# A change to a kernel

A Trainium2 kernel in Tile. Each change is traced through the code before it is run; then its result is given, and at the end why.

## The inputs

From the reference program:

~~~python
kernel_name = 'mk_macaron_d2_jaxref_r8_d034b1'
~~~

The reference program's inputs, by name, type and shape:

~~~text
L0_attn_x: float32 [8, 256, 128]
L0_attn_Wqkv: float32 [384, 128]
L0_attn_Wproj: float32 [128, 128]
L0_attn_bproj: float32 [128]
L0_ffn_norm_g: float32 [128]
L0_ffn_norm_b: float32 [128]
L0_ffn_slot_g: float32 [128]
L0_ffn_slot_b: float32 [128]
L0_ffn_scale: float32 [1]
L0_ffn_slot_embeds: float32 [16, 64, 128]
L0_ffn_Wg: float32 [16, 128, 256]
L0_ffn_bg: float32 [16, 256]
L0_ffn_Wu: float32 [16, 128, 256]
L0_ffn_bu: float32 [16, 256]
L0_ffn_Wd: float32 [16, 256, 128]
L0_ffn_bd: float32 [16, 128]
L1_attn_Wq: float32 [128, 128]
L1_attn_Wk: float32 [128, 128]
L1_attn_Wv: float32 [128, 128]
L1_attn_Wo: float32 [128, 128]
L1_attn_bo: float32 [128]
L1_attn_proj: float32 [16, 32, 8]
L1_ffn_w1_w: float32 [512, 128]
L1_ffn_w1_s: float32 [512]
L1_ffn_w2_w: float32 [512, 128]
L1_ffn_w2_s: float32 [512]
L1_ffn_h1_w: float32 [512, 512]
L1_ffn_h1_s: float32 [512]
L1_ffn_h2_w: float32 [512, 512]
L1_ffn_h2_s: float32 [512]
L1_ffn_w3_w: float32 [128, 512]
L1_ffn_w3_s: float32 [128]
~~~

## The kernel

This version passes the check below. Lines that stand in the diff are not repeated here, as marked.

~~~python
from contextlib import ExitStack
import concourse.bass as bass
import concourse.tile as tile
from concourse import mybir
from concourse.bass import ts
from concourse.masks import make_identity
from concourse._compat import with_exitstack
F32 = mybir.dt.float32
AF = mybir.ActivationFunctionType
ALU = mybir.AluOpType
AX = mybir.AxisListType
P = 128
@with_exitstack
# ... lines 14 to 49 stand in the diff
        if turn[0] % 2:
            nc.vector.tensor_copy(dst, src)
        else:
            nc.scalar.copy(dst, src)
    def load(name, shape, src=None, eng=nc.sync):
# ... lines 55 to 85 stand in the diff
    w1 = load("w1T", [P, NH])
    w2w = load("w2T", [P, NH])
    s1 = load("s1", [P, NO])
# ... lines 89 to 97 stand in the diff
    wv = load("WvT", [P, D])
    wo = load("WoT", [P, D])
    bo = load("bo", [P, D], i["bo"].partition_broadcast(P))
    proj = load("projT", [P, M])
    ident = const.tile([P, P], F32, tag="ident", name="ident")
    make_identity(nc, ident)
    def block_mask(n, value, name):
        w = P // n
        t = const.tile([P, n], F32, tag=name, name=name)
        nc.gpsimd.memset(t, value)
        nc.gpsimd.affine_select(
            out=t, in_=t, compare_op=ALU.is_ge, fill=0.0, base=0,
            pattern=[[-w, n]], channel_multiplier=1,
        )
        nc.gpsimd.affine_select(
            out=t, in_=t, compare_op=ALU.is_ge, fill=0.0, base=w - 1,
            pattern=[[w, n]], channel_multiplier=-1,
        )
        return t
    m16 = block_mask(H, 1.0, "m16")
# ... lines 118 to 164 stand in the diff
        proj.unsqueeze(1).to_broadcast([P, H, M]),
# ... lines 166 to 175 stand in the diff
            got = front(n)
            if before is not None:
# ... lines 178 to 521 stand in the diff
    from concourse.bass_utils import run_bass_kernel_spmd
    def get(name):
        return np.asarray(inputs[name])
    def columns(a):
# ... lines 526 to 540 stand in the diff
        **{k + "T": get("L1_attn_" + k).T for k in ("Wq", "Wk", "Wv", "Wo")},
        "bo": get("L1_attn_bo"),
        "projT": get("L1_attn_proj").transpose(0, 2, 1).reshape(P, -1),
        **{k + "T": get(f"L1_ffn_{k}_w").T for k in ("w1", "w2", "h1", "h2", "w3")},
        "s1": columns(get("L1_ffn_w1_s")),
        "s2": columns(get("L1_ffn_w2_s")),
        "hs1": columns(get("L1_ffn_h1_s")),
        "hs2": columns(get("L1_ffn_h2_s")),
        "s3": get("L1_ffn_w3_s"),
    }
    nc = bacc.Bacc("TRN2", target_bir_lowering=False, num_devices=1)
    arrays, aps = {}, {}
    for name, a in laid.items():
        a = np.ascontiguousarray(a)
        arrays[f"in_{name}"] = a
        aps[name] = nc.dram_tensor(
            f"in_{name}", a.shape, mybir.dt.from_np(a.dtype), kind="ExternalInput"
        ).ap()
    out = nc.dram_tensor("out_0", (8, 256, 128), F32, kind="ExternalOutput").ap()
    with tile.TileContext(nc) as tc:
        macaron_kernel(tc, aps, out)
    return run_bass_kernel_spmd(nc, [arrays], core_ids=[0]).results[0]["out_0"]
~~~

## The check

Each version is built for the chip and then run in the instruction-level simulator with its race detector on. The run must end, and the outputs must be finite and agree with the reference within bounds. A version can fail by a data race, a semaphore race, a deadlock, NaN or inf, wrong values, a read of memory that it has not written, or a refusal by the build. The simulator fills memory that was never written with NaN and refuses most reads of bytes that still belong to an earlier tile. Tile gives a tile its slot at its first write; tiles of one tag take their slots in the order in which the code first writes them, while other ready work may be reordered; a deadlock over slots is found when the kernel is built. The race detector takes semaphore waits and drains, with what follows from them, as order. Queue order serves between TensorE's matmuls and transposes, except in the row-tile case below; on another engine it does not order a compute instruction's write after an earlier compute instruction's read, whatever the distance. It also counts as data races, when nothing orders them, two engines on one PSUM bank and 32-partition quadrant, reads included; two matmuls from different row tiles of one tiling mode into one bank and quadrant; and two Pool instructions in which different Q7 cores both read or both write the same 16 partitions, the cores being counted from each operand's start partition. A wait on an engine's compute instruction covers its earlier compute instructions. Most reads of SBUF or PSUM bytes last written under another tensor's name are refused, padding included.

## Change 1, to the kernel above

~~~diff
--- before.py
+++ after.py
@@ -14,36 +14,36 @@
 def macaron_kernel(ctx: ExitStack, tc: tile.TileContext, i: dict, out: bass.AP):
     nc = tc.nc
     B, N, D = out.shape
-    G, BG = 2, 4
     TT = N // P
-    NT = BG * TT
+    NT = B * TT
     E, S, F = 16, 64, 256
     NS = E * S
     NJ = NS // P
     H, DK, M = 16, 8, 32
     NH = 512
     NO = NH // P
+    S1 = S + 1
+    NB = B // 2
     const = ctx.enter_context(tc.tile_pool(name="const", bufs=1))
-    xp = ctx.enter_context(tc.tile_pool(name="xp", bufs=1))
-    yp = ctx.enter_context(tc.tile_pool(name="yp", bufs=2))
+    yp = ctx.enter_context(tc.tile_pool(name="yp", bufs=5))
     ytp = ctx.enter_context(tc.tile_pool(name="ytp", bufs=3))
     b16 = ctx.enter_context(tc.tile_pool(name="b16", bufs=1))
-    b8 = ctx.enter_context(tc.tile_pool(name="b8", bufs=4))
-    w4 = ctx.enter_context(tc.tile_pool(name="w4", bufs=7))
-    w2 = ctx.enter_context(tc.tile_pool(name="w2", bufs=4))
+    b8 = ctx.enter_context(tc.tile_pool(name="b8", bufs=8))
+    w4 = ctx.enter_context(tc.tile_pool(name="w4", bufs=6))
+    wep = ctx.enter_context(tc.tile_pool(name="wep", bufs=3))
     sm = ctx.enter_context(tc.tile_pool(name="sm", bufs=4))
     psa = ctx.enter_context(tc.tile_pool(name="psa", bufs=3, space=bass.MemoryType.PSUM))
     psb = ctx.enter_context(tc.tile_pool(name="psb", bufs=2, space=bass.MemoryType.PSUM))
-    def pa(shape):
-        return psa.tile(shape, F32, tag="a", name="pa")
-    def pb(shape):
-        return psb.tile(shape, F32, tag="b", name="pb")
-    def t4(shape):
-        return w4.tile(shape, F32, tag="w4", name="t4")
-    def t2(shape):
-        return w2.tile(shape, F32, tag="w2", name="t2")
-    def t8(shape):
-        return b8.tile(shape, F32, tag="b8", name="t8")
+    def pa(shape, name="pa"):
+        return psa.tile(shape, F32, tag="a", name=name)
+    def pb(shape, name="pb"):
+        return psb.tile(shape, F32, tag="b", name=name)
+    def t4(shape, name="t4"):
+        return w4.tile(shape, F32, tag="w4", name=name)
+    def t8(shape, name="t8"):
+        return b8.tile(shape, F32, tag="b8", name=name)
+    def small(shape, name, bufs=None):
+        return sm.tile(shape, F32, tag=name, name=name, bufs=bufs)
     turn = [0]
     def evacuate(dst, src):
         turn[0] += 1
@@ -55,31 +55,23 @@
         t = const.tile(shape, F32, tag=name, name=name)
         eng.dma_start(t, i[name] if src is None else src)
         return t
-    xs = [xp.tile([P, NT, D], F32, tag=f"x{g}", name=f"x{g}") for g in range(G)]
+    x = const.tile([P, NT, D], F32, tag="x", name="x")
     xin = i["L0_attn_x"].rearrange("b (p t) d -> p b t d", t=TT)
     xout = out.rearrange("b (p t) d -> p b t d", t=TT)
-    def x_of(g):
-        return xs[g].rearrange("p (b t) d -> p b t d", t=TT)
-    nc.sync.dma_start(x_of(0), xin[:, 0:BG])
-    se_raw = t4([P, NJ, D])
+    def x_of(b, n=1):
+        return x[:, b * TT : (b + n) * TT, :].rearrange("p (b t) d -> p b t d", t=TT)
+    for q in range(4):
+        nc.sync.dma_start(x_of(2 * q, 2), xin[:, 2 * q : 2 * q + 2])
+    se_raw = t4([P, NJ, D], "se_raw")
     nc.scalar.dma_start(se_raw, i["slot_embeds"].rearrange("(j p) d -> p j d", p=P))
-    ng = load("norm_g", [P, 1])
-    nb = load("norm_b", [P, 1])
-    sg = load("slot_g", [P, 1])
-    sb = load("slot_b", [P, 1])
-    sc = load("scale", [P, 1], i["scale"].partition_broadcast(P))
-    nc.sync.dma_start(x_of(1), xin[:, BG : 2 * BG])
-    wg = const.tile([P, E, F], F32, tag="wg", name="wg")
-    wu = const.tile([P, E, F], F32, tag="wu", name="wu")
-    wd = const.tile([P, E, 2, D], F32, tag="wd", name="wd")
-    bg = load("bg", [P, E, 2], eng=nc.scalar)
-    bu = load("bu", [P, E, 2], eng=nc.scalar)
-    bd = load("bd", [P, E], eng=nc.scalar)
-    for q in range(4):
-        e4 = slice(4 * q, 4 * q + 4)
-        nc.sync.dma_start(wg[:, e4, :], i["Wg"][e4].rearrange("e d f -> d e f"))
-        nc.gpsimd.dma_start(wu[:, e4, :], i["Wu"][e4].rearrange("e d f -> d e f"))
-        nc.sync.dma_start(wd[:, e4], i["Wd"][e4].rearrange("e (c p) o -> p e c o", p=P))
+    sg = load("slot_g", [P, 1], eng=nc.scalar)
+    sb = load("slot_b", [P, 1], eng=nc.scalar)
+    sc = load("scale", [P, 1], i["scale"].partition_broadcast(P), eng=nc.scalar)
+    ng = load("norm_g", [P, 1], eng=nc.scalar)
+    nb = load("norm_b", [P, 1], eng=nc.scalar)
+    bg = load("bg", [P, E, 2], eng=nc.gpsimd)
+    bu = load("bu", [P, E, 2], eng=nc.gpsimd)
+    bd = load("bd", [P, E, D], i["bd"].partition_broadcast(P), eng=nc.gpsimd)
     wqkv = load("WqkvT", [P, 3 * D])
     wproj = load("WprojT", [P, D])
     bproj = load("bproj", [P, D], i["bproj"].partition_broadcast(P))
@@ -89,9 +81,7 @@
     s2 = load("s2", [P, NO])
     hs1 = load("hs1", [P, NO])
     hs2 = load("hs2", [P, NO])
-    h1w = load("h1T", [P, NO, NH], i["h1T"].rearrange("(k p) o -> p k o", p=P))
-    h2w = load("h2T", [P, NO, NH], i["h2T"].rearrange("(k p) o -> p k o", p=P))
-    w3 = load("w3T", [P, NO, D], i["w3T"].rearrange("(k p) o -> p k o", p=P))
+    w3s = load("w3T", [P, NO, D], i["w3T"].rearrange("(k p) o -> p k o", p=P))
     s3 = load("s3", [P, D], i["s3"].partition_broadcast(P))
     wq = load("WqT", [P, D])
     wk = load("WkT", [P, D])
@@ -118,47 +108,52 @@
     half16 = block_mask(H, 0.5, "half16")
     m4 = block_mask(4, 1.0, "m4")
     EPS = 1e-5
-    eps = const.tile([P, 1], F32, tag="eps", name="eps")
-    nc.gpsimd.memset(eps, EPS)
-    eps2 = const.tile([P, 1], F32, tag="eps2", name="eps2")
-    nc.gpsimd.memset(eps2, EPS * EPS)
-    def normalize(y, x, twice):
-        mv = sm.tile([P, NT, 2], F32, tag="mv", name="mv")
-        for t in range(NT):
-            st = sm.tile([P, 6], F32, tag="st", name="st")
+    power = const.tile([P, NJ], F32, tag="power", name="power")
+    nc.gpsimd.memset(power, -0.5)
+    def normalize(y, x, n, twice):
+        mv = small([P, n, 2], "mv")
+        for t in range(n):
+            st = small([P, 6], "st")
             nc.vector.bn_stats(st, x[:, t, :])
             nc.vector.bn_aggr(mv[:, t, :], st)
-        sd = sm.tile([P, NT], F32, tag="sd", name="sd")
-        if twice:
-            nc.scalar.activation(sd, mv[:, :, 1], AF.Sqrt, bias=eps2, scale=1.0 + EPS)
-        else:
-            nc.scalar.activation(sd, mv[:, :, 1], AF.Sqrt, bias=eps, scale=1.0)
-        rs = sm.tile([P, NT], F32, tag="rs", name="rs")
-        nc.vector.reciprocal(rs, sd)
-        for t in range(NT):
-            nc.vector.tensor_scalar(
+        rs = small([P, n], "rs")
+        nc.gpsimd.tensor_scalar(
+            rs, mv[:, :, 1], 1.0 + EPS if twice else 1.0, EPS * EPS if twice else EPS,
+            ALU.mult, ALU.add,
+        )
+        nc.gpsimd.tensor_tensor(rs, rs, power[:, 0:n], ALU.pow)
+        for t in range(n):
+            nc.gpsimd.tensor_scalar(
                 y[:, t, :], x[:, t, :], mv[:, t, 0:1], rs[:, t : t + 1], ALU.subtract, ALU.mult
             )
-    def transposed(y, half, finish):
-        pt = pb([P, 4, P])
-        for t in range(4):
-            nc.tensor.transpose(pt[:, t, :], y[:, 4 * half + t, :], ident)
-        yt = ytp.tile([P, 512], F32, tag="yt", name="yt")
+    def norm(tiles, twice):
+        n = len(tiles)
+        y = yp.tile([P, n, D], F32, tag="y", name="y")
+        normalize(y, x[:, tiles[0] : tiles[0] + n, :], n, twice)
+        return y
+    def transposed(y, n, finish):
+        pt = pb([P, n, P], "pty")
+        for t in range(n):
+            nc.tensor.transpose(pt[:, t, :], y[:, t, :], ident)
+        yt = ytp.tile([P, n * P], F32, tag="yt", name="yt")
         finish(yt, pt.rearrange("p t c -> p (t c)"))
         return yt
     gs = const.tile([P, 1], F32, tag="gs", name="gs")
     bs = const.tile([P, 1], F32, tag="bs", name="bs")
     nc.vector.tensor_mul(gs, sg, sc)
     nc.vector.tensor_mul(bs, sb, sc)
-    se_n = t4([P, NJ, D])
-    normalize(se_n, se_raw, False)
-    seT = const.tile([P, NS], F32, tag="seT", name="seT")
-    pse = pa([P, NJ, P])
+    se_n = t4([P, NJ, D], "se_n")
+    normalize(se_n, se_raw, NJ, False)
+    seT = [const.tile([P, NJ, 2, S], F32, tag=f"seT{k}", name=f"seT{k}") for k in range(2)]
+    pse = pa([P, NJ, P], "pse")
     for j in range(NJ):
         nc.tensor.transpose(pse[:, j, :], se_n[:, j, :], ident)
     nc.vector.tensor_scalar(
-        seT, pse.rearrange("p j c -> p (j c)"), gs, bs, ALU.mult, ALU.add
+        seT[0].rearrange("p j k s -> p (j k s)"), pse.rearrange("p j c -> p (j c)"),
+        gs, bs, ALU.mult, ALU.add,
     )
+    for k in range(2):
+        nc.gpsimd.tensor_copy(seT[1][:, :, k, :], seT[0][:, :, 1 - k, :])
     pbd = const.tile([P, H, M], F32, tag="pbd", name="pbd")
     nc.gpsimd.tensor_tensor(
         pbd,
@@ -166,10 +161,8 @@
         m16.unsqueeze(2).to_broadcast([P, H, M]),
         ALU.mult,
     )
-    s3h = const.tile([P, D], F32, tag="s3h", name="s3h")
-    nc.gpsimd.tensor_scalar(s3h, s3, 0.5, None, ALU.mult)
-    w3s = const.tile([P, NO, D], F32, tag="w3s", name="w3s")
-    nc.gpsimd.tensor_tensor(w3s, w3, s3h.unsqueeze(1).to_broadcast([P, NO, D]), ALU.mult)
+    nc.gpsimd.tensor_scalar(s3, s3, 0.5, None, ALU.mult)
+    nc.gpsimd.tensor_tensor(w3s, w3s, s3.unsqueeze(1).to_broadcast([P, NO, D]), ALU.mult)
     def pipelined(items, front, back):
         before = None
         for n in items:
@@ -178,344 +171,361 @@
                 back(*before)
             before = (n, got)
         back(*before)
-    def moe(g, y):
-        x = xs[g]
+    def dispatch(b, y, slots):
         def affine(dst, src):
             nc.vector.tensor_scalar(dst, src, ng, nb, ALU.mult, ALU.add)
-        yt = [transposed(y, half, affine) for half in range(2)]
-        slots = b16.tile([P, NJ, BG, 2, S], F32, tag="slots", name="slots")
-        comb = [t8([P, NJ, N]) for _ in range(BG)]
-        rsum = sm.tile([P, NT], F32, tag="rsum", name="rsum", bufs=2)
-        ssum = sm.tile([P, NT], F32, tag="ssum", name="ssum", bufs=2)
-        def keys(b):
-            return yt[b // 2][:, (b % 2) * N : (b % 2 + 1) * N]
-        def combine_front(b, t):
-            pl = pa([P, NS])
-            for h in range(2):
-                nc.tensor.matmul(
-                    pl[:, ts(h, 512)], keys(b)[:, ts(t, P)], seT[:, ts(h, 512)],
-                    start=True, stop=True,
-                )
-            mx = sm.tile([P, 1], F32, tag="mx", name="mx")
+        yt = transposed(y, TT, affine)
+        se = seT[b % 2].rearrange("p j k s -> p j (k s)")
+        comb = t8([P, NJ, N], "comb")
+        for h in range(2):
+            pl = pa([P, 4, N], "pl")
+            for j in range(4):
+                nc.tensor.matmul(pl[:, j, :], se[:, 4 * h + j, :], yt, start=True, stop=True)
+            raw = comb[:, 4 * h : 4 * h + 4, :]
+            nc.scalar.copy(raw, pl)
+            mx = small([P, 4], "mx")
             nc.vector.tensor_reduce(mx, pl, AX.X, ALU.max, negate=True)
-            ex = t4([P, NS])
-            n = b * TT + t
-            nc.scalar.activation(ex, pl, AF.Exp, bias=mx, accum_out=ssum[:, n : n + 1])
-            return ex
-        def combine_back(b, t, ex):
-            pt = pa([P, NJ, P])
-            for j in range(NJ):
-                nc.tensor.transpose(pt[:, j, :], ex[:, ts(j, P)], ident)
-            for h in range(2):
-                evacuate(comb[b][:, ts(h, 4), ts(t, P)], pt[:, ts(h, 4), :])
-        def dispatch_front(b, h):
-            pl = pa([P, 4, N])
-            for j in range(4):
-                nc.tensor.matmul(
-                    pl[:, j, :], seT[:, ts(4 * h + j, P)], keys(b), start=True, stop=True
-                )
-            mx = sm.tile([P, 4], F32, tag="mx4", name="mx4")
-            nc.vector.tensor_reduce(mx, pl, AX.X, ALU.max, negate=True)
-            ex = t4([P, 4, N])
-            su = sm.tile([P, 4], F32, tag="su4", name="su4")
+            ex = t4([P, 4, N], "ex")
+            su = small([P, 4], "su")
             for j in range(4):
                 nc.scalar.activation(
-                    ex[:, j, :], pl[:, j, :], AF.Exp,
+                    ex[:, j, :], raw[:, j, :], AF.Exp,
                     bias=mx[:, j : j + 1], accum_out=su[:, j : j + 1],
                 )
-            rs = sm.tile([P, 4], F32, tag="rs4", name="rs4")
+            rs = small([P, 4], "rsu")
             nc.vector.reciprocal(rs, su)
             nc.gpsimd.tensor_tensor(ex, ex, rs.unsqueeze(2).to_broadcast([P, 4, N]), ALU.mult)
-            return ex
-        def dispatch_back(b, h, ex):
-            pt = pa([P, TT, 4, P])
+            pt = pa([P, TT, 4, P], "pt")
+            dm = t4([P, TT, 4 * P], "dm")
             for t in range(TT):
                 for j in range(4):
                     nc.tensor.transpose(pt[:, t, j, :], ex[:, j, ts(t, P)], ident)
-            dm = t4([P, TT, 4 * P])
+                evacuate(dm[:, t, :], pt[:, t].rearrange("p j c -> p (j c)"))
+            po = pb([P, 4, 2, S], "pos")
             for t in range(TT):
-                evacuate(dm[:, t, :], pt[:, t].rearrange("p j c -> p (j c)"))
-            po = pb([P, 4, P])
-            for t in range(TT):
-                nc.tensor.matmul(
-                    po.rearrange("p j s -> p (j s)"), y[:, b * TT + t, :], dm[:, t, :],
+                nc.tensor.matmul(
+                    po.rearrange("p j k s -> p (j k s)"), y[:, t, :], dm[:, t, :],
                     start=(t == 0), stop=(t == TT - 1),
                 )
+            blocks = slice(1, 3) if b % 2 else slice(0, 4, 3)
             nc.vector.tensor_scalar(
-                slots[:, 4 * h : 4 * h + 4, b].rearrange("p j k s -> p j (k s)"), po, ng, nb,
-                ALU.mult, ALU.add,
-            )
-        steps = []
-        for b in range(BG):
-            for k in range(2):
-                steps += [(dispatch_front, dispatch_back, b, k), (combine_front, combine_back, b, k)]
-        pipelined(steps, lambda s: s[0](*s[2:]), lambda s, ex: s[1](*s[2:], ex))
-        nc.vector.reciprocal(rsum, ssum)
-        nc.vector.tensor_scalar_mul(rsum, rsum, 0.5)
-        def expert_front(e):
-            pe = pa([P, 2, 2, BG * S])
-            rhs = slots[:, e // 2, :, e % 2, :]
-            for k, w in enumerate((wg, wu)):
+                slots[:, 4 * h : 4 * h + 4, b // 2, blocks, 0:S], po, ng, nb, ALU.mult, ALU.add
+            )
+        pm = small([P, N], "pm", bufs=2)
+        nc.vector.tensor_reduce(pm, comb.rearrange("p j n -> p n j"), AX.X, ALU.max)
+        pt = pb([P, TT, P], "ptm")
+        for t in range(TT):
+            nc.tensor.transpose(pt[:, t, :], pm[:, ts(t, P)], ident)
+        mn = small([P, TT], "mn")
+        nc.vector.tensor_reduce(mn, pt, AX.X, ALU.max)
+        pbc = pb([P, N], "pbc")
+        for t in range(TT):
+            nc.tensor.matmul(
+                pbc[:, ts(t, P)], mn[:, t : t + 1].to_broadcast([P, P]), ident,
+                start=True, stop=True,
+            )
+        mb = small([P, N], "mb", bufs=2)
+        nc.scalar.copy(mb, pbc)
+        for h in range(2):
+            raw = comb[:, 4 * h : 4 * h + 4, :]
+            nc.gpsimd.tensor_tensor(
+                raw, raw, mb.unsqueeze(1).to_broadcast([P, 4, N]), ALU.subtract
+            )
+            nc.scalar.activation(raw, raw, AF.Exp)
+        return comb
+    def experts(slots):
+        eo = slots.rearrange("p j a k s -> p j (a k s)").rearrange(
+            "p j (b n) -> p j b n", n=2 * S1
+        )
+        def front(e):
+            we = wep.tile([P, 6 * P], F32, tag="we", name="we")
+            nc.sync.dma_start(we, i["We"][e])
+            rhs = slots[:, e // 2, :, e % 2 :: 2, 0:S]
+            ht = t4([P, 2, B * S], "ht")
+            for c in range(2):
+                pe = pa([P, 2, B * S], "pe")
+                for k in range(2):
+                    nc.tensor.matmul(
+                        pe[:, k, :], we[:, ts(2 * k + c, P)], rhs, start=True, stop=True
+                    )
+                ga = w4.tile([P, B * S], F32, tag="ga", name="ga", bufs=3)
+                nc.scalar.activation(ga, pe[:, 0, :], AF.Gelu, bias=bg[:, e, c : c + 1])
+                nc.vector.scalar_tensor_tensor(
+                    ht[:, c, :], pe[:, 1, :], bu[:, e, c : c + 1], ga, ALU.add, ALU.mult
+                )
+            return we, ht
+        def back(e, got):
+            we, ht = got
+            j, k = e // 2, e % 2
+            po = pb([P, NB, P], "poe")
+            for q in range(NB):
                 for c in range(2):
                     nc.tensor.matmul(
-                        pe[:, k, c, :], w[:, e, ts(c, P)], rhs, start=True, stop=True
+                        po[:, q, :], ht[:, c, ts(q, P)], we[:, ts(4 + c, P)],
+                        start=(c == 0), stop=(c == 1),
                     )
-            ga = t2([P, 2, BG * S])
-            ht = t2([P, 2, BG * S])
-            for c in range(2):
-                nc.scalar.activation(ga[:, c, :], pe[:, 0, c, :], AF.Gelu, bias=bg[:, e, c : c + 1])
-                nc.vector.scalar_tensor_tensor(
-                    ht[:, c, :], pe[:, 1, c, :], bu[:, e, c : c + 1], ga[:, c, :], ALU.add, ALU.mult
-                )
-            return ht
-        def expert_back(e, ht):
-            po = pb([P, BG * S])
-            for c in range(2):
-                nc.tensor.matmul(po, wd[:, e, c, :], ht[:, c, :], start=(c == 0), stop=(c == 1))
-            nc.vector.tensor_scalar(
-                slots[:, e // 2, :, e % 2, :], po.rearrange("p (b s) -> p b s", b=BG),
-                bd[:, e : e + 1], None, ALU.add,
-            )
-        pipelined(range(E), expert_front, expert_back)
-        def out_front(b):
-            pt = pa([P, NJ, P])
+            for u in range(2):
+                rows = slice(u * S, (u + 1) * S)
+                nc.vector.tensor_tensor(
+                    eo[rows, j, (u ^ k) :: 2, 0:D], po[rows],
+                    bd[rows, e, :].unsqueeze(1).to_broadcast([S, NB, D]), ALU.add,
+                )
+            if k:
+                nc.gpsimd.memset(eo[:, j, :, D : D + 1], 2.0)
+        pipelined(range(E), front, back)
+        return eo
+    def combine(b, comb, eo):
+        po = pb([P, TT, 256], "poc")
+        for t in range(TT):
             for j in range(NJ):
-                nc.tensor.transpose(
-                    pt[:, j, :], slots[:, j, b].rearrange("p k s -> p (k s)"), ident
-                )
-            eo = t4([P, NJ, D])
-            for h in range(2):
-                evacuate(eo[:, ts(h, 4), :], pt[:, ts(h, 4), :])
-            return eo
-        def out_back(b, eo):
-            for t in range(TT):
-                n = b * TT + t
-                po = pb([P, D])
-                for j in range(NJ):
-                    nc.tensor.matmul(
-                        po, comb[b][:, j, ts(t, P)], eo[:, j, :],
-                        start=(j == 0), stop=(j == NJ - 1),
-                    )
-                nc.vector.scalar_tensor_tensor(
-                    x[:, n, :], po, rsum[:, n : n + 1], x[:, n, :], ALU.mult, ALU.add
-                )
-        pipelined(range(BG), out_front, out_back)
-    def plus_bias(x, bias):
-        nc.gpsimd.tensor_tensor(x, x, bias.unsqueeze(1).to_broadcast([P, NT, D]), ALU.add)
-    def project(x, b, ot, w):
-        po = pb([P, TT, D])
+                nc.tensor.matmul(
+                    po[:, t, 0 : D + 1], comb[:, j, ts(t, P)], eo[:, j, b, 0 : D + 1],
+                    start=(j == 0), stop=(j == NJ - 1),
+                )
+        rc = small([P, TT], "rc")
+        nc.vector.reciprocal(rc, po[:, :, D])
+        for t in range(TT):
+            n = b * TT + t
+            nc.vector.scalar_tensor_tensor(
+                x[:, n, :], po[:, t, 0:D], rc[:, t : t + 1], x[:, n, :], ALU.mult, ALU.add
+            )
+    def tiles(b, n=1):
+        return list(range(b * TT, (b + n) * TT))
+    def plus_bias(b, bias):
+        xb = x[:, ts(b, TT), :]
+        nc.gpsimd.tensor_tensor(xb, xb, bias.unsqueeze(1).to_broadcast([P, TT, D]), ALU.add)
+    def project(b, ot, w):
+        po = pb([P, TT, D], "pop")
         for t in range(TT):
             nc.tensor.matmul(po[:, t, :], ot[:, ts(t, P)], w, start=True, stop=True)
         xb = x[:, ts(b, TT), :]
         nc.vector.tensor_tensor(xb, po, xb, ALU.add)
-    def linear_attention(g, y):
-        x = xs[g]
-        yt = [transposed(y, half, evacuate) for half in range(2)]
-        plus_bias(x, bproj)
-        def features(b):
-            keys = yt[b // 2][:, (b % 2) * N : (b % 2 + 1) * N]
-            pq = pa([P, 2, 512])
-            kv = pq[:, 0, :].rearrange("p (k t c) -> p k t c", k=2, t=TT)
+    def linear_front(b, y):
+        yt = transposed(y, TT, evacuate)
+        plus_bias(b, bproj)
+        pq = pa([P, 2, 512], "pq")
+        kv = pq[:, 0, :].rearrange("p (k t c) -> p k t c", k=2, t=TT)
+        for t in range(TT):
+            nc.tensor.matmul(
+                kv[:, :, t, :], yt[:, ts(t, P)], wqkv[:, D : 3 * D], start=True, stop=True
+            )
+        nc.tensor.matmul(pq[:, 1, 0:N], wqkv[:, 0:D], yt, start=True, stop=True)
+        kq = t4([P, 2, 2, N], "kq")
+        nc.vector.tensor_scalar(kq[:, :, 1, :], pq[:, :, 0:N], 0.0, None, ALU.min)
+        nc.scalar.activation(kq[:, :, 1, :], kq[:, :, 1, :], AF.Exp)
+        nc.vector.scalar_tensor_tensor(
+            kq[:, :, 0, :], pq[:, :, 0:N], 0.0, kq[:, :, 1, :], ALU.max, ALU.add
+        )
+        v1 = small([P, TT, D + 1], "vl", bufs=2)
+        nc.scalar.copy(v1[:, :, 0:D], kv[:, 1])
+        nc.gpsimd.memset(v1[:, :, D : D + 1], 1.0)
+        return kq, v1
+    def linear_back(b, got):
+        kq, v1 = got
+        pk = pb([P, D + 1], "pk")
+        for t in range(TT):
+            nc.tensor.matmul(
+                pk, kq[:, 0, 0, ts(t, P)], v1[:, t, :], start=(t == 0), stop=(t == TT - 1)
+            )
+        kv = small([P, D + H], "kvl", bufs=2)
+        nc.vector.tensor_tensor(
+            kv[:, 0:D].rearrange("p (h d) -> p h d", h=H),
+            pk[:, 0:D].rearrange("p (h d) -> p h d", h=H),
+            m16.unsqueeze(2).to_broadcast([P, H, DK]), ALU.mult,
+        )
+        nc.vector.tensor_scalar(kv[:, D : D + H], m16, pk[:, D : D + 1], None, ALU.mult)
+        po = pb([P, TT, 256], "pol")
+        for t in range(TT):
+            nc.tensor.matmul(
+                po[:, t, 0 : D + H], kq[:, 1, 0, ts(t, P)], kv, start=True, stop=True
+            )
+        project(b, divided(po, D, H, 1e-6), wproj)
+    def divided(po, at, n, eps):
+        rd = small([P, TT, n], "rd")
+        nc.vector.tensor_scalar(rd, po[:, :, at : at + n], eps, None, ALU.add)
+        nc.vector.reciprocal(rd, rd)
+        oh = small([P, TT, D], "oh", bufs=2)
+        nc.vector.tensor_tensor(
+            oh.rearrange("p t (h d) -> p t h d", h=n),
+            po[:, :, 0:D].rearrange("p t (h d) -> p t h d", h=n),
+            rd.unsqueeze(3).to_broadcast([P, TT, n, D // n]), ALU.mult,
+        )
+        pt = pb([P, TT, P], "pto")
+        for t in range(TT):
+            nc.tensor.transpose(pt[:, t, :], oh[:, t, :], ident)
+        ot = small([P, N], "ot", bufs=2)
+        evacuate(ot, pt.rearrange("p t c -> p (t c)"))
+        return ot
+    def glu_in(y):
+        yt = transposed(y, 4, evacuate)
+        h0 = t8([P, NO, 512], "h0")
+        for o in range(NO):
+            ph = pa([P, 2, 512], "ph")
+            nc.tensor.matmul(ph[:, 0, :], w1[:, ts(o, P)], yt, start=True, stop=True)
+            nc.tensor.matmul(ph[:, 1, :], w2w[:, ts(o, P)], yt, start=True, stop=True)
+            si = w4.tile([P, 512], F32, tag="ga", name="si", bufs=3)
+            nc.scalar.activation(si, ph[:, 0, :], AF.Silu, scale=s1[:, o : o + 1])
+            nc.vector.scalar_tensor_tensor(
+                h0[:, o, :], ph[:, 1, :], s2[:, o : o + 1], si, ALU.mult, ALU.mult
+            )
+        return h0
+    def hidden(h, w, s):
+        to = t8([P, NO, 512], "h")
+        for o in range(NO):
+            ph = pa([P, 512], "ph1")
+            for c in range(NO):
+                nc.tensor.matmul(
+                    ph, w[:, c, ts(o, P)], h[:, c, :], start=(c == 0), stop=(c == NO - 1)
+                )
+            nc.scalar.activation(to[:, o, :], ph, AF.Gelu, scale=s[:, o : o + 1])
+        return to
+    def glu_out(k, h):
+        po = pb([P, 4, D], "pog")
+        for t in range(4):
+            for c in range(NO):
+                nc.tensor.matmul(
+                    po[:, t, :], h[:, c, ts(t, P)], w3s[:, c, :],
+                    start=(c == 0), stop=(c == NO - 1),
+                )
+        xk = x[:, 4 * k : 4 * k + 4, :]
+        nc.vector.tensor_tensor(xk, po, xk, ALU.add)
+    def favor_front(b, y):
+        yt = transposed(y, TT, evacuate)
+        plus_bias(b, bo)
+        pq = pa([P, 2, 2, N], "pq")
+        nc.tensor.matmul(pq[:, 0, 0, :], wq, yt, start=True, stop=True)
+        nc.tensor.matmul(pq[:, 0, 1, :], wk, yt, start=True, stop=True)
+        for t in range(TT):
+            nc.tensor.matmul(
+                pq[:, 1, 0, ts(t, P)], yt[:, ts(t, P)], wv, start=True, stop=True
+            )
+        qk = t4([P, 2, 2, N], "qk")
+        nc.scalar.activation(qk[:, 0], pq[:, 0], AF.Copy, scale=DK ** -0.5)
+        nc.gpsimd.tensor_tensor(qk[:, 1], qk[:, 0], qk[:, 0], ALU.mult)
+        v1 = small([P, TT, 4, M + 1], "v1", bufs=2)
+        for t in range(TT):
+            nc.vector.tensor_copy(
+                v1[:, t, :, 0:M], pq[:, 1, 0, ts(t, P)].rearrange("p (c d) -> p c d", c=4)
+            )
+        nc.gpsimd.memset(v1[:, :, :, M : M + 1], 1.0)
+        phi = [t4([P, TT, 512], "phi") for _ in range(2)]
+        for k in (1, 0):
             for t in range(TT):
-                nc.tensor.matmul(
-                    kv[:, :, t, :], keys[:, ts(t, P)], wqkv[:, D : 3 * D], start=True, stop=True
-                )
-            nc.tensor.matmul(pq[:, 1, 0:N], wqkv[:, 0:D], keys, start=True, stop=True)
-            kq = t4([P, 2, 512])
-            low = t2([P, 2, N])
-            nc.vector.tensor_scalar(low, pq[:, :, 0:N], 0.0, None, ALU.min)
-            nc.scalar.activation(low, low, AF.Exp)
-            nc.vector.scalar_tensor_tensor(
-                kq[:, :, 0:N], pq[:, :, 0:N], 0.0, low, ALU.max, ALU.add
-            )
-            v1 = sm.tile([P, TT, D + 1], F32, tag="v1", name="v1")
-            nc.scalar.copy(v1[:, :, 0:D], kv[:, 1])
-            nc.gpsimd.memset(v1[:, :, D : D + 1], 1.0)
-            return kq, v1
-        def sums(b, kq, v1):
-            pk = pb([P, D + 1])
+                pw = pa([P, 2, 512], "pw")
+                nc.tensor.matmul(
+                    pw[:, 0, :], qk[:, 0, k, ts(t, P)], pbd.rearrange("p h m -> p (h m)"),
+                    start=True, stop=True,
+                )
+                nc.tensor.matmul(
+                    pw[:, 1, 0:H], qk[:, 1, k, ts(t, P)], half16, start=True, stop=True
+                )
+                xw = pw[:, 0, :].rearrange("p (h m) -> p h m", h=H)
+                mx = small([P, H], "mx16")
+                nc.vector.tensor_reduce(mx, xw, AX.X, ALU.max)
+                nc.vector.tensor_tensor(mx, pw[:, 1, 0:H], mx, ALU.add)
+                u = phi[k][:, t, :]
+                nc.vector.tensor_tensor(
+                    u.rearrange("p (h m) -> p h m", h=H), xw,
+                    mx.unsqueeze(2).to_broadcast([P, H, M]), ALU.subtract,
+                )
+                nc.scalar.activation(u, u, AF.Exp)
+                nc.gpsimd.tensor_scalar(u, u, 1e-6, None, ALU.add)
+        return v1, phi
+    def favor_back(b, got):
+        v1, phi = got
+        pk = pb([P, 4, M + 1], "pkf")
+        for c in range(4):
             for t in range(TT):
                 nc.tensor.matmul(
-                    pk, kq[:, 0, ts(t, P)], v1[:, t, :], start=(t == 0), stop=(t == TT - 1)
-                )
-            m = m16.unsqueeze(2).to_broadcast([P, H, DK])
-            nc.vector.tensor_tensor(
-                kq[:, 0, N : N + D].rearrange("p (h d) -> p h d", h=H),
-                pk[:, 0:D].rearrange("p (h d) -> p h d", h=H), m, ALU.mult,
-            )
-            nc.vector.tensor_scalar(
-                kq[:, 0, N + D : N + 2 * D].rearrange("p (h d) -> p h d", h=H),
-                m, pk[:, D : D + 1], None, ALU.mult,
-            )
-        def divide(b, kq):
-            pn = pb([P, 2, N])
-            for k in range(2):
-                nc.tensor.matmul(
-                    pn[:, k, :], kq[:, 0, N + k * D : N + (k + 1) * D], kq[:, 1, 0:N],
-                    start=True, stop=True,
-                )
-            den = t2([P, N])
-            nc.vector.tensor_scalar(den, pn[:, 1, :], 1e-6, None, ALU.add)
-            nc.vector.reciprocal(den, den)
-            nc.vector.tensor_tensor(kq[:, 1, N : 2 * N], pn[:, 0, :], den, ALU.mult)
-        got = [features(b) for b in range(BG)]
-        for b in range(BG):
-            sums(b, *got[b])
-        for b in range(BG):
-            divide(b, got[b][0])
-        for b in range(BG):
-            project(x, b, got[b][0][:, 1, N : 2 * N], wproj)
-    def glu(g, y):
-        x = xs[g]
-        yt = [transposed(y, half, evacuate) for half in range(2)]
-        h0 = [t8([P, NO, 512]) for _ in range(2)]
-        for k in range(2):
-            for o in range(NO):
-                ph = pa([P, 2, 512])
-                nc.tensor.matmul(ph[:, 0, :], w1[:, ts(o, P)], yt[k], start=True, stop=True)
-                nc.tensor.matmul(ph[:, 1, :], w2w[:, ts(o, P)], yt[k], start=True, stop=True)
-                si = t2([P, 512])
-                nc.scalar.activation(si, ph[:, 0, :], AF.Silu, scale=s1[:, o : o + 1])
-                nc.vector.scalar_tensor_tensor(
-                    h0[k][:, o, :], ph[:, 1, :], s2[:, o : o + 1], si, ALU.mult, ALU.mult
-                )
-        def hidden(h, w, s):
-            to = t8([P, NO, 512])
-            for o in range(NO):
-                ph = pa([P, 512])
-                for c in range(NO):
-                    nc.tensor.matmul(
-                        ph, w[:, c, ts(o, P)], h[:, c, :], start=(c == 0), stop=(c == NO - 1)
-                    )
-                nc.scalar.activation(to[:, o, :], ph, AF.Gelu, scale=s[:, o : o + 1])
-            return to
-        h1 = [hidden(h, h1w, hs1) for h in h0]
-        h2 = [hidden(h, h2w, hs2) for h in h1]
-        for k in range(2):
-            po = pb([P, 4, D])
-            for t in range(4):
-                for c in range(NO):
-                    nc.tensor.matmul(
-                        po[:, t, :], h2[k][:, c, ts(t, P)], w3s[:, c, :],
-                        start=(c == 0), stop=(c == NO - 1),
-                    )
-            xk = x[:, 4 * k : 4 * k + 4, :]
-            nc.vector.tensor_tensor(xk, po, xk, ALU.add)
-    def favor_attention(g, y):
-        x = xs[g]
-        yt = [transposed(y, half, evacuate) for half in range(2)]
-        plus_bias(x, bo)
-        def heads(b):
-            keys = yt[b // 2][:, (b % 2) * N : (b % 2 + 1) * N]
-            pq = pa([P, 2, 2, N])
-            nc.tensor.matmul(pq[:, 0, 0, :], wq, keys, start=True, stop=True)
-            nc.tensor.matmul(pq[:, 0, 1, :], wk, keys, start=True, stop=True)
-            for t in range(TT):
-                nc.tensor.matmul(
-                    pq[:, 1, 0, ts(t, P)], keys[:, ts(t, P)], wv, start=True, stop=True
-                )
-            qk = t4([P, 2, 2, N])
-            nc.scalar.activation(qk[:, 0], pq[:, 0], AF.Copy, scale=DK ** -0.5)
-            nc.gpsimd.tensor_tensor(qk[:, 1], qk[:, 0], qk[:, 0], ALU.mult)
-            v1 = sm.tile([P, TT, 4, M + 1], F32, tag="v1", name="v1")
-            for t in range(TT):
-                nc.vector.tensor_copy(
-                    v1[:, t, :, 0:M], pq[:, 1, 0, ts(t, P)].rearrange("p (c d) -> p c d", c=4)
-                )
-            nc.gpsimd.memset(v1[:, :, :, M : M + 1], 1.0)
-            return qk, v1
-        def phi_front(step):
-            qk, v1, phi, k, t = step
-            pw = pa([P, 2, 512])
-            nc.tensor.matmul(
-                pw[:, 0, :], qk[:, 0, k, ts(t, P)], pbd.rearrange("p h m -> p (h m)"),
-                start=True, stop=True,
-            )
-            nc.tensor.matmul(
-                pw[:, 1, 0:H], qk[:, 1, k, ts(t, P)], half16, start=True, stop=True
-            )
-            xw = pw[:, 0, :].rearrange("p (h m) -> p h m", h=H)
-            mx = sm.tile([P, H], F32, tag="mx16", name="mx16")
-            nc.vector.tensor_reduce(mx, xw, AX.X, ALU.max)
-            nc.vector.tensor_tensor(mx, pw[:, 1, 0:H], mx, ALU.add)
-            u = phi[k][:, t, :]
-            nc.vector.tensor_tensor(
-                u.rearrange("p (h m) -> p h m", h=H), xw,
-                mx.unsqueeze(2).to_broadcast([P, H, M]), ALU.subtract,
-            )
-            nc.scalar.activation(u, u, AF.Exp)
-            nc.gpsimd.tensor_scalar(u, u, 1e-6, None, ALU.add)
-        def sums(v1, phi):
-            pk = pb([P, 4, M + 1])
+                    pk[:, c, :], phi[1][:, t, ts(c, P)], v1[:, t, c, :],
+                    start=(t == 0), stop=(t == TT - 1),
+                )
+        kv = small([P, 4, M + 4], "kv", bufs=2)
+        nc.vector.tensor_tensor(
+            kv[:, :, 0:M].rearrange("p c (j d) -> p c j d", j=4),
+            pk[:, :, 0:M].rearrange("p c (j d) -> p c j d", j=4),
+            m4.unsqueeze(1).unsqueeze(3).to_broadcast([P, 4, 4, DK]), ALU.mult,
+        )
+        nc.vector.tensor_tensor(
+            kv[:, :, M : M + 4], pk[:, :, M : M + 1].to_broadcast([P, 4, 4]),
+            m4.unsqueeze(1).to_broadcast([P, 4, 4]), ALU.mult,
+        )
+        pt = pa([P, TT, 4, P], "ptq")
+        qt = t4([P, TT, 4, P], "qt")
+        for t in range(TT):
             for c in range(4):
-                for t in range(TT):
-                    nc.tensor.matmul(
-                        pk[:, c, :], phi[1][:, t, ts(c, P)], v1[:, t, c, :],
-                        start=(t == 0), stop=(t == TT - 1),
-                    )
-            kv = sm.tile([P, 4, M + 4], F32, tag="kv", name="kv")
+                nc.tensor.transpose(pt[:, t, c, :], phi[0][:, t, ts(c, P)], ident)
+            evacuate(qt[:, t], pt[:, t])
+        po = pb([P, TT, 4, M + 4], "pof")
+        for t in range(TT):
             for c in range(4):
-                nc.vector.tensor_tensor(
-                    kv[:, c, 0:M].rearrange("p (j d) -> p j d", j=4),
-                    pk[:, c, 0:M].rearrange("p (j d) -> p j d", j=4),
-                    m4.unsqueeze(2).to_broadcast([P, 4, DK]), ALU.mult,
-                )
-                nc.vector.tensor_scalar(kv[:, c, M : M + 4], m4, pk[:, c, M : M + 1], None, ALU.mult)
-            pt = pa([P, TT, 4, P])
-            qt = t4([P, TT, 4, P])
-            for t in range(TT):
-                for c in range(4):
-                    nc.tensor.transpose(pt[:, t, c, :], phi[0][:, t, ts(c, P)], ident)
-                evacuate(qt[:, t], pt[:, t])
-            return kv, qt
-        def divide(kv, qt):
-            po = pb([P, TT, 4, M + 4])
-            for t in range(TT):
-                for c in range(4):
-                    nc.tensor.matmul(
-                        po[:, t, c, :], qt[:, t, c, :], kv[:, c, :], start=True, stop=True
-                    )
-            rd = sm.tile([P, TT * 4, 4], F32, tag="rd", name="rd")
-            pof = po.rearrange("p t c n -> p (t c) n")
-            nc.vector.tensor_scalar(rd, pof[:, :, M : M + 4], 1e-6 * M, None, ALU.add)
-            nc.vector.reciprocal(rd, rd)
-            oh = sm.tile([P, TT * 4, M], F32, tag="oh", name="oh", bufs=2)
-            nc.vector.tensor_tensor(
-                oh.rearrange("p c (j d) -> p c j d", j=4),
-                pof[:, :, 0:M].rearrange("p c (j d) -> p c j d", j=4),
-                rd.unsqueeze(3).to_broadcast([P, TT * 4, 4, DK]), ALU.mult,
-            )
-            pt = pb([P, TT, P])
-            for t in range(TT):
-                nc.tensor.transpose(
-                    pt[:, t, :], oh[:, 4 * t : 4 * t + 4, :].rearrange("p c d -> p (c d)"), ident
-                )
-            ot = sm.tile([P, N], F32, tag="ot", name="ot", bufs=2)
-            evacuate(ot, pt.rearrange("p t c -> p (t c)"))
-            return ot
-        def front(b):
-            qk, v1 = heads(b)
-            phi = [t4([P, TT, 512]) for _ in range(2)]
-            for k in (1, 0):
-                for t in range(TT):
-                    phi_front((qk, v1, phi, k, t))
-            return v1, phi
-        def back(b, got):
-            project(x, b, divide(*sums(*got)), wo)
-        pipelined(range(BG), front, back)
-    layers = [moe, linear_attention, moe, glu, favor_attention, glu]
-    def norm(n, g):
-        y = yp.tile([P, NT, D], F32, tag="y", name="y")
-        normalize(y, xs[g], layers[n] is moe)
-        return y
-    ys = [norm(0, g) for g in range(G)]
-    for n, layer in enumerate(layers):
-        for g in range(G):
-            layer(g, ys[g])
-            if n + 1 < len(layers):
-                ys[g] = norm(n + 1, g)
-            else:
-                nc.sync.dma_start(xout[:, g * BG : (g + 1) * BG], x_of(g))
+                nc.tensor.matmul(
+                    po[:, t, c, :], qt[:, t, c, :], kv[:, c, :], start=True, stop=True
+                )
+        rd = small([P, TT * 4, 4], "rdf")
+        pof = po.rearrange("p t c n -> p (t c) n")
+        nc.vector.tensor_scalar(rd, pof[:, :, M : M + 4], 1e-6 * M, None, ALU.add)
+        nc.vector.reciprocal(rd, rd)
+        oh = small([P, TT, D], "oh", bufs=2)
+        nc.vector.tensor_tensor(
+            oh.rearrange("p t (c j d) -> p (t c) j d", c=4, j=4),
+            pof[:, :, 0:M].rearrange("p c (j d) -> p c j d", j=4),
+            rd.unsqueeze(3).to_broadcast([P, TT * 4, 4, DK]), ALU.mult,
+        )
+        pt2 = pb([P, TT, P], "pto")
+        for t in range(TT):
+            nc.tensor.transpose(pt2[:, t, :], oh[:, t, :], ident)
+        ot = small([P, N], "ot", bufs=2)
+        evacuate(ot, pt2.rearrange("p t c -> p (t c)"))
+        project(b, ot, wo)
+    def moe(ys, after):
+        slots = b16.tile([P, NJ, NB, 4, S1], F32, tag="slots", name="slots")
+        combs = [dispatch(b, ys[b], slots) for b in range(B)]
+        eo = experts(slots)
+        for b in range(B):
+            combine(b, combs[b], eo)
+            after(b)
+    ys = [norm(tiles(b), True) for b in range(B)]
+    waiting = []
+    nexts = {}
+    def then_linear(b):
+        waiting.append((b, linear_front(b, norm(tiles(b), False))))
+        if len(waiting) > 1:
+            linear_done()
+    def linear_done():
+        b, got = waiting.pop(0)
+        linear_back(b, got)
+        nexts[b] = norm(tiles(b), True)
+    moe(ys, then_linear)
+    linear_done()
+    h1w, h2w = [], []
+    def then_glu(b):
+        if b == 0:
+            for w, name in ((h1w, "h1T"), (h2w, "h2T")):
+                t = t8([P, NO, NH], name)
+                nc.sync.dma_start(t, i[name].rearrange("(k p) o -> p k o", p=P))
+                w.append(t)
+        if b % 2:
+            nexts[b // 2] = norm(tiles(b - 1, 2), False)
+    moe([nexts[b] for b in range(B)], then_glu)
+    def glu(ys, after):
+        for q in range(2):
+            ks = (2 * q, 2 * q + 1)
+            h = [glu_in(ys[k]) for k in ks]
+            h = [hidden(a, h1w[0], hs1) for a in h]
+            h = [hidden(a, h2w[0], hs2) for a in h]
+            for k, a in zip(ks, h):
+                glu_out(k, a)
+                after(k)
+    def then_favor(k):
+        for b in (2 * k, 2 * k + 1):
+            nexts[b] = norm(tiles(b), False)
+    glu([nexts[k] for k in range(NB)], then_favor)
+    pipelined(range(B), lambda b: favor_front(b, nexts[b]), favor_back)
+    glu(
+        [norm(tiles(2 * k, 2), False) for k in range(NB)],
+        lambda k: nc.sync.dma_start(xout[:, 2 * k : 2 * k + 2], x_of(2 * k, 2)),
+    )
 def kernel(**inputs):
     import numpy as np
     import concourse.bacc as bacc
@@ -526,15 +536,23 @@
         a = a.reshape(*a.shape[:-1], -1, P)
         return np.moveaxis(a, -1, 0)
     f0 = "L0_ffn_"
+    wd = get(f0 + "Wd")
     laid = {
         "L0_attn_x": get("L0_attn_x"),
         "slot_embeds": get(f0 + "slot_embeds").reshape(-1, P),
         **{k: get(f0 + k).reshape(P, 1) for k in ("norm_g", "norm_b", "slot_g", "slot_b")},
         "scale": get(f0 + "scale"),
-        **{k: get(f0 + k) for k in ("Wg", "Wu", "Wd")},
+        "We": np.concatenate(
+            [
+                get(f0 + "Wg"),
+                get(f0 + "Wu"),
+                wd.reshape(wd.shape[0], 2, P, P).transpose(0, 2, 1, 3).reshape(-1, P, 2 * P),
+            ],
+            axis=2,
+        ),
         "bg": columns(get(f0 + "bg")),
         "bu": columns(get(f0 + "bu")),
-        "bd": get(f0 + "bd").T,
+        "bd": get(f0 + "bd"),
         "WqkvT": get("L0_attn_Wqkv").T,
         "WprojT": get("L0_attn_Wproj").T,
         "bproj": get("L0_attn_bproj"),
~~~

### Trace

1. The hunks, in order.
- Pools: `yp` 2→5, `b8` 4→8, `w4` 7→6, new `wep` (3). `xp` and `w2` go. `psa` (3) and `psb` (2) keep their counts.
- Loads: one `x` [P,16,128]. `wg/wu/wd` are replaced by per-expert `we`. `bd` becomes [P,16,128].
- `h1w/h2w` move into tag `b8`. `w3T` loads into `w3s`.
- `normalize` moves to GpSimd with `ALU.pow`. `norm` allocates tag `y` per call. `seT` becomes two tiles.
- `s3` and `w3s` are scaled in place.
- Main body: `dispatch`, `experts`, `combine`, the linear, glu and favor stages are rewritten over all 8 batches. `slots` is [P,8,4,4,65].
- Host: `We` is concatenated and `bd` is not transposed.

2. PSUM. The largest `a` tile holds 1024 fp32 (`pse`, `pl`, `pe` [P,2,512]), so 2 banks × 3 = 6. The largest `b` tile holds 512 fp32 (`pty` with n=4, `pos`, `poe`, `poc`), so 1 bank × 2 = 2. The total is 8 banks, which fits.

3. SBUF per partition. Does it fit?
- `const`: x 8, bd 8, seT 8, pbd 2, wqkv 1.5, w1/w2w 4, w3s 2, and nine [P,128] tiles (wproj, bproj, s3, wq, wk, wv, wo, bo, ident) 4.5, plus about 0.9 of small tiles. That is about 38.9 KiB.
- `yp`: 5×2 = 10. `ytp`: 3×2 = 6. `slots`: 8·4·4·65·4 = 33280 B = 32.5. `b8`: 8×8 = 64. `w4`: 6×4 = 24, plus `ga` 3×2 = 6. `wep`: 3×3 = 9. Together 151.5 KiB.
- `sm`: pm 2, mb 2, vl 2, v1 2.1, kvl 1.1, kv 1.1, oh 2, ot 2, rd/rdf/mx16 about 1.3, the rest about 1. That is about 16.7 KiB.
- Sum about 207.1 KiB. The Trainium skill, SBUF — State Buffer, gives about 208 KiB usable, so a byte count is needed.
- Large pools: 10240+6144+33280+65536+24576+6144+9216 = 155136.
- `const`: 8192·3 + 2048 + 1536 + 4096 + 2048 + 4608 = 38912. Small tiles: bg, bu, proj 384; m16, half16 128; about 13 tiles padded to 32 B, 416; power 32. That makes 39872.
- `sm`: pm 2048, mb 2048, vl 2×1056 = 2112, v1 2112, kvl 1152, kv 1152, oh 2048, ot 2048, rd 512, rdf 512, mx16 256, mv 256. Then st, rs, mx, su, rsu, mn, rc at 128 each = 896. That makes 17152.
- Total 212160 B against about 212,800 B. It fits by about 670 B if the padding is 32 B per partition. The exact reserve of the allocator is not printed, so this margin is thin.

4. Tag `y`, first moe. `ys = [norm(tiles(b), True) for b in range(B)]` makes 8 tiles on 5 slots. Does y5 need a release that cannot come? y0 is last read by the `pos` matmuls in `dispatch(0)`, which need nothing from y5..y7. The y5 write is held and other ready work moves ahead. Dispatch 0..7 use 8 `comb` tiles on 8 `b8` slots. This closes.

5. Tag `y`, between the two moes. In code order the tiles are L0, L1, N0, L2, N1, …, L7, N6, N7. L is `norm(tiles(b), False)` in `then_linear` and N is `nexts[b] = norm(tiles(b), True)`.
- L_b is released after its transposes in `linear_front`.
- N_b is released only after the second `dispatch(b, …)` reads it, including `matmul(po…, y[:, t, :], dm…)`.
- Counting: N0 is written after L1, N1 after L2, N2 after L3, N3 after L4, N4 after L5. At that point N0..N4 hold all five slots.
- L6 is next in the tag's order and needs one of N0..N4 released.

6. Can second-moe `dispatch(0)` run far enough to free N0? Its reads of `y` are the transposes and the `pos` matmuls.
- The transposes write `pt = pb(…"pty")`, tag `b`, and then `yt`.
- Tiles of one tag are first written in code order. In tag `b`, this `pty` comes after `pty` for L6, `pty` for L7, `poc` for b=7 and the `linear_back` tiles for 5, 6, 7.
- `pty` for L6 is first written by `transpose(pt[:, t, :], y[:, t, :], ident)`, which reads L6.
- So N0's first reader needs L6 written, and L6 needs N0 (or N1..N4, which are later still) released.
- The other tags give the same block. `comb` in `b8` has free slots once combine 0.. finish, but `slots` (bufs=1) of the second moe needs combine 7 done. `dm` in `w4` follows `kq` for L6 and L7.
- The cycle holds on every schedule: L6 needs a `y` slot, the slot needs dispatch(0) of moe two, that needs tag `b` order, and tag `b` order needs L6.

7. Recheck of step 4 under the same rule. y5 needs y0 released. y0's readers use tags `b`, `a`, `yt`, `w4` and `b8`, whose earlier tiles are only setup tiles (`se_raw`, `se_n`, `pse`). None depends on y5, so step 4 stands. The difference in step 6 is that L6's consumers precede N0's consumers in the shared tags.

8. Later uses of `y`. `then_favor` writes `nexts[b]` for two batches per k while G2, G3 are live. After q=0 the live set is G2, G3, F0..F3, which is six tiles on five slots, but G2 can be released by `glu_in` without F3. After q=1, F0..F7 need 8 slots. F5 needs F0 read by `favor_front(0)`, whose `pty` follows `pog` for k=3, and that `pog` needs no F tile. This part resolves.

9. `b8` in glu: h1T, h2T and two h tiles per stage with releases give at most 6 live of 8. No block.

10. Coverage of `slots`/`eo`. Each batch row of `eo` is 130 wide. Dispatch writes blocks {1,2} or {0,3}, columns 0:64, so all four blocks are written. `back` writes 0:128 and the memset writes column 128. `combine` reads 0:129, all written. `front(e+1)` reads k=1 blocks before `back(e)` overwrites them, since the code order puts front first. The matmul `rhs` has three free dims with 512 elements.

11. Operand legality. GpSimd touches only SBUF in `normalize`, `mb` and the memsets. Whether GpSimd accepts `ALU.pow` or two pointer scalars, the Trainium skill does not say. The stationary operand `mn[...].to_broadcast([P, P])` has step 0, and its legality is likewise not stated. `po[rows]` and `bd[rows]` start on the same partition. Each vector op has at most one PSUM tensor input.

12. Weighing. The slot cycle on tag `y` (steps 5–6) follows from printed lines and holds on every schedule, and it is found at build. A refusal of `pow`, of the broadcast stationary operand, or of the thin SBUF margin is possible and could come first, but nothing printed establishes one. The forecast is a deadlock over `y` slots reported when the kernel is built.

Verdict before the run: it deadlocks (chance of passing: 6 in 100).

### Result

The version deadlocked.

~~~text
DeadlockException: Deadlock detected!
Tile we_2922 (needed by I-2923, InstDMACopy from kernel.py::242) is waiting for a slot of tag 'we' (without tag= or offset=, a tile's tag is its name) of pool 'wep' (bufs=3); all of that tag's slots are held by we_2854, we_2869, we_2895.
Tile y_1960 (needed by I-1971, InstTensorScalarPtr from kernel.py::126) is waiting for a slot of tag 'y' (without tag= or offset=, a tile's tag is its name) of pool 'yp' (bufs=5); all of that tag's slots are held by y_1578, y_1665, y_1752, y_1839, y_1926.
If the tiles on a line above must be live at the same time, raise bufs= for their tag or give some of them another tag.
  line 578, in kernel: with tile.TileContext(nc) as tc:
~~~

## Trying a fix

Steps 5 and 6 found it: y_1960 is L6, and y_1578 to y_1926 are N0 to N4, filling bufs=5. The we_2922 line merely follows. L7 beside N0 to N5 needs seven slots; splitting two-tile and four-tile norms supplies eight without more space.

~~~diff
--- before.py
+++ after.py
@@ -129,5 +129,5 @@
     def norm(tiles, twice):
         n = len(tiles)
-        y = yp.tile([P, n, D], F32, tag="y", name="y")
+        y = yp.tile([P, n, D], F32, tag=f"y{n}", name=f"y{n}", bufs=B if n == TT else 1)
         normalize(y, x[:, tiles[0] : tiles[0] + n, :], n, twice)
         return y
~~~

Eight 1 KiB slots hold N0 to N7 with every L released by its own transposes, so L6 no longer waits for the second dispatch. One 2 KiB slot serves the glu norms in turn: each glu_in frees it, and the waiting norms hold at most three of four mv and rs slots. The total stays 10240 B. Pow on GpSimd, the thin SBUF margin and faults hidden behind the build remain the risk. Chance of passing: 71 in 100.

The patched version passed the check.

The pass confirms that one tag of eight 1 KiB slots and one of a single 2 KiB slot end the deadlock within the build's space; the patched version was not run on a chip. The patch cures the fault. It gives up the several slots that let four-tile norms wait ready together. Creating each second-`moe` tile just before its `dispatch` is another place to mend.

## Why change 1 failed

The deciding rule is Tile's, as the check states it: tiles of one tag are first written in code order, so a tile held for a later stage can block that stage through a second shared tag. Before the change, `layer(g, ys[g])` came before `ys[g] = norm(n + 1, g)`: each new `y` took the slot of a tile whose readers all stood earlier in the code.

On a chip. The build stops while the instructions are being ordered, so no program exists and nothing reaches a chip.

The trace in hindsight. The forecast was right. Steps 5 and 6 decided it.

Step 3 puts "about 13 tiles padded to 32 B, 416". The printed code gives 12, 384 B, so the total is 212128 B and the margin about 700 B. The patch leaves the `yp` total at 10240 B, and the pass shows that the version fits.

Step 6 lists `slots` under "give the same block". N0's release needs only the transposes and `pos` matmuls, so tag `b` alone closes the cycle; `slots` is not needed for it.

The patched version keeps `ALU.pow` and the broadcast `mn` operand, so its pass settles step 11's doubts about them for build and simulator. Step 8's count on five shared slots was not tested: the patch gives the four-tile norms their own tag and the two-tile norms eight slots.

To carry over. When a change produces a tile early for a later stage, list the tag's tiles in code order and count those held until that stage starts. If they reach `bufs` while the current stage still needs that tag, check whether their readers queue behind the current stage in another shared tag or need its results.
